# A change to a kernel

A Trainium2 kernel in Tile. Each change is traced through the code before it is run; then its result is given, and at the end why.

## The inputs

From the reference program:

~~~python
kernel_name = 'mk_adj_resnorm_d4_adj_128_351ec7'
~~~

The reference program's inputs, by name, type and shape:

~~~text
x: float32 [4096, 128]
adj: float32 [4096, 4096]
L0_gnn_W: float32 [128, 128]
L0_gnn_a: float32 [256, 1]
L1_gnn_W0: float32 [3, 128, 256]
L1_gnn_b0: float32 [256]
L1_gnn_W1: float32 [3, 256, 128]
L1_gnn_b1: float32 [128]
L2_gnn_weight: float32 [128, 128]
L2_gnn_att_src: float32 [1, 4, 32]
L2_gnn_att_dst: float32 [1, 4, 32]
L2_gnn_bias: float32 [128]
L3_gnn_W_self: float32 [128, 128]
L3_gnn_W_neigh: float32 [128, 128]
~~~

## The kernel

This version passes the check below. Parts that the changes do not touch are left out, as marked.

~~~python
from collections import deque
from contextlib import ExitStack
import numpy as np
import concourse.bass as bass
import concourse.tile as tile
from concourse import mybir
from concourse.masks import make_identity
from concourse._compat import with_exitstack
F32 = mybir.dt.float32
BF16 = mybir.dt.bfloat16
I32 = mybir.dt.int32
AF = mybir.ActivationFunctionType
ALU = mybir.AluOpType
AX = mybir.AxisListType
PSUM = bass.MemoryType.PSUM
P = 128
IB = 512
TB = IB // P
WB = 2 * IB
OWN, OWN4 = 704, 576
LN_EPS = 1e-5
ALPHA = 0.2
E_MAX = 60.0
GAP = 64.0
@with_exitstack
def adj_resnorm_d4(ctx: ExitStack, tc: tile.TileContext, x_in, xT_in, adj, adjT, w0g, w0gT, a0, w1a, b1a,
                   w1b, b1b, w2, w2T, att_src, att_dst, b2, w3s, w3n, out):
    nc = tc.nc
    N, F = x_in.shape
    NT = N // P
    NB = N // IB
    NW = N // WB
    HID = w1a.shape[2]
    HH = HID // P
    H = att_src.shape[1]
    FO = F // H
    const = ctx.enter_context(tc.tile_pool(name="const", bufs=1))
    state = ctx.enter_context(tc.tile_pool(name="state", bufs=1))
    small = ctx.enter_context(tc.tile_pool(name="small", bufs=3))
    def load_const(src, shape, name):
        t = const.tile(shape, F32, name=name)
        nc.scalar.dma_start(t, src)
        return t
    x = state.tile([P, NT, F], F32, name="x")
    xT = state.tile([P, N], F32, name="xT")
# ... lines 46 to 53 left out
    ATS = load_const(att_src.rearrange("o h f -> (h f) o"), [P, 1], "ATS")
    ATD = load_const(att_dst.rearrange("o h f -> (h f) o"), [P, 1], "ATD")
    B2R = load_const(b2.to_broadcast([P, F]), [P, F], "B2R")
    W2S = const.tile([P, F + H], F32, name="W2S")
    nc.scalar.dma_start(W2S[:, 0:F], w2T)
    W3 = const.tile([P, 2, F], F32, name="W3")
    nc.scalar.dma_start(W3[:, 0, :], w3n)
    nc.scalar.dma_start(W3[:, 1, :], w3s)
    ident = const.tile([P, P], F32, name="ident")
    make_identity(nc, ident)
    eps = const.tile([P, 1], F32, name="eps")
    nc.vector.memset(eps, LN_EPS)
    ones = const.tile([P, 1], F32, name="ones")
    nc.vector.memset(ones, 1.0)
    rdeg = const.tile([P, NT], F32, name="rdeg")
    mv = const.tile([P, NT, 2], F32, name="mv")
    es = const.tile([P, NT, H], F32, name="es")
    cs = const.tile([P, NT, H], F32, name="cs")
    deg = const.tile([P, NT, NW + 1], F32, name="deg")
    flag = const.tile([1, 1], I32, name="flag")
    WD = const.tile([P, 96], F32, name="WD")
    selD = const.tile([96, H, P], BF16, name="selD")
    def later_constants(psum, name):
        with tc.tile_pool(name="setup", bufs=1) as pool:
            att = pool.tile([P, 2, H], F32, name="att")
# ... lines 79 to 84 left out
            pw = psum.tile([P, 2, H], F32, name=name)
# ... lines 86 to 89 left out
            rows = pool.tile([96, H], F32, name="rows")
# ... lines 91 to 93 left out
            mean = pool.tile([P, P], F32, name="mean")
            nc.vector.memset(mean, 1.0 / F)
            pw = psum.tile([P, 2 * F], F32, name=name)
            nc.tensor.matmul(pw, mean, W3.rearrange("p s f -> p (s f)"), start=True, stop=True)
            nc.vector.tensor_sub(W3.rearrange("p s f -> p (s f)"), W3.rearrange("p s f -> p (s f)"), pw)
    def chunk(pool, src, ib, c, name="chunk"):
        t = pool.tile([P, TB, IB], F32, name=name)
        nc.sync.dma_start(t, src[ib, c])
        return t
    def transpose4(pool, name, src):
        p = pool.tile([P, TB, P], F32, name=name)
        for k in range(TB):
            nc.tensor.transpose(p[:, k, :], src(k), ident)
        return p
    def stats(r, t):
        st = small.tile([P, 6], F32, name="st")
        nc.vector.bn_stats(st, r)
        nc.vector.bn_aggr(mv[:, t, :], st)
    def normalize(r, ts):
        s = small.tile([P, len(ts)], F32, name="rstd")
        nc.scalar.activation(s, mv[:, ts[0]:ts[-1] + 1, 1], AF.Sqrt, bias=eps)
        nc.vector.reciprocal(s, s)
        for k, t in enumerate(ts):
            nc.vector.tensor_scalar(r[:, k, :], r[:, k, :], mv[:, t, 0:1], s[:, k:k + 1],
                                    op0=ALU.subtract, op1=ALU.mult)
    def normalize_x(g, pool, name):
        normalize(x[:, g * TB:(g + 1) * TB, :], range(g * TB, (g + 1) * TB))
        p = transpose4(pool, name, lambda k: x[:, g * TB + k, :])
        nc.scalar.copy(xT[:, g * IB:(g + 1) * IB], p.rearrange("p k i -> p (k i)"))
    def layer0_general(ps_acc, ps_tr, ps_mm):
        nc.scalar.dma_start(xT, xT_in)
        nc.scalar.dma_start(x, x_in.rearrange("(t p) f -> p t f", p=P))
        with tc.tile_pool(name="g0", bufs=1) as l0:
            hw = state.tile([P, NT, F], F32, name="hw", tag="v")
            ep = l0.tile([P, N], F32, name="ep")
            em = l0.tile([P, N], F32, name="em")
            with tc.tile_pool(name="g0a", bufs=2) as l0a, tc.tile_pool(name="g0ld", bufs=4) as ld:
                u = l0a.tile([P, NT, 2], F32, name="u", bufs=1)
                for g in range(NB):
                    blk = slice(g * IB, (g + 1) * IB)
                    pT = ps_acc.tile([P, IB], F32, name="pacc")
                    nc.tensor.matmul(pT, W0, xT[:, blk], start=True, stop=True)
                    hwT = l0a.tile([P, IB], F32, name="hwT")
                    nc.scalar.copy(hwT, pT)
                    pn = ps_mm.tile([P, TB, F], F32, name="pmm")
# ... lines 139 to 142 left out
                    pu = ps_tr.tile([P, TB, 2], F32, name="ptr")
# ... lines 144 to 146 left out
                up = l0a.tile([P, NT, 2, 3], BF16, name="up", bufs=1)
                un = l0a.tile([P, NT, 2, 3], BF16, name="un", bufs=1)
# ... lines 149 to 154 left out
                sel = l0a.tile([6, 2, P], F32, name="sel", bufs=1)
# ... lines 156 to 158 left out
                for ib in range(NB):
                    pe = ps_acc.tile([6, IB], F32, name="pacc")
                    for c in range(NB):
                        a = chunk(ld, adjT, ib, c)
                        pos = l0a.tile([P, TB, IB], BF16, name="pos")
                        neg = l0a.tile([P, TB, IB], BF16, name="neg")
# ... lines 165 to 172 left out
                    parts = l0a.tile([6, IB], F32, name="parts")
                    nc.scalar.copy(parts, pe)
                    for s, e in ((0, ep), (1, em)):
                        pb = ps_mm.tile([P, IB], F32, name="pmm")
# ... lines 177 to 180 left out
                lo = l0a.tile([P, 2], F32, name="lo", bufs=1)
# ... lines 182 to 186 left out
            with tc.tile_pool(name="g0r", bufs=2) as l0r:
                for t in range(NT):
                    a = l0r.tile([P, N], F32, name="arow")
                    nc.sync.dma_start(a.rearrange("p (w i) -> p w i", w=NW), adj[:, t // 2, :, t % 2, :].rearrange("w p i -> p w i"))
                    s = l0r.tile([P, N], F32, name="s")
                    m = small.tile([P, 1], F32, name="m")
                    mq = small.tile([P, 4], F32, name="mq")
                    nc.vector.scalar_tensor_tensor(s, a, 0.0, ep, op0=ALU.is_gt, op1=ALU.mult)
                    for h in range(4):
                        q = slice(h * N // 4, (h + 1) * N // 4)
                        sn = l0r.tile([P, N // 4], F32, name="sn")
# ... lines 198 to 202 left out
                    z = small.tile([P, 1], F32, name="zr")
# ... lines 204 to 206 left out
                    gT = l0r.tile([P, NT, P], F32, name="gT", bufs=1)
                    po = ps_acc.tile([P, F], F32, name="pacc")
# ... lines 209 to 217 left out
    def layer0(ld, ps_acc, ps_tr, ps_mm):
        with tc.tile_pool(name="l0", bufs=1) as l0, tc.tile_pool(name="l0w", bufs=2) as l0w, \
                tc.tile_pool(name="l0k", bufs=3) as l0k, \
                tc.tile_pool(name="ps_den", bufs=2, space=PSUM) as ps_den:
            hw = state.tile([P, NT, F], F32, name="hw", tag="v")
            numT = state.tile([P, N], F32, name="numT", tag="yn")
            edges = xT
            u = l0.tile([P, NT, 2], F32, name="u")
            both = l0.tile([P, NT, 32], BF16, name="both")
            xp = l0.tile([P, NT, 32], BF16, name="xp")
            e = l0.tile([P, NT], F32, name="e")
            xe = l0.tile([P, NT], F32, name="xe")
            den = l0.tile([P, NT], F32, name="den")
            bad = l0.tile([P, NB * NB + 2], F32, name="bad")
            sel = l0.tile([P, 2], F32, name="sel")
# ... lines 233 to 238 left out
            def split3(dst, col, v):
                for part in range(3):
                    nc.vector.tensor_copy(dst[:, :, col + part], v)
                    if part < 2:
                        nc.vector.tensor_sub(v, v, dst[:, :, col + part])
            WA = l0.tile([P, F + 2], F32, name="WA")
            pw = ps_mm.tile([P, 2], F32, name="pmm")
# ... lines 246 to 248 left out
            for g in range(NB):
                tb = slice(g * TB, (g + 1) * TB)
                for half in range(2):
                    two = slice(g * TB + 2 * half, g * TB + 2 * half + 2)
                    pn = ps_mm.tile([P, 2, F + 2], F32, name="pmm")
# ... lines 254 to 260 left out
            def masks(a):
                pos = l0w.tile([P, TB, IB], BF16, name="pos", bufs=4)
                nc.vector.tensor_scalar(pos, a, 0.0, None, op0=ALU.is_gt)
                return pos
            def edge_sums(pe, pos, j, wgt, first, last):
                for k in range(TB):
                    nc.tensor.matmul(pe[32 * k:32 * k + 32, :], wgt[:, j * TB + k, :], pos[:, k, :],
                                     start=first, stop=last)
            def columns(parts):
                pc = ps_tr.tile([P, TB, 2], F32, name="ptr")
                for k in range(TB):
                    nc.tensor.matmul(pc[:, k, :], parts[:, k * P:(k + 1) * P], sel, start=True, stop=True)
                return pc
            def product(p, j, a, first, last):
                for k in range(TB):
                    nc.tensor.matmul(p, hw[:, j * TB + k, :], a[:, k, :], start=first and k == 0,
                                     stop=last and k == TB - 1)
            def diagonal(i, p, pe, a, pos):
                product(p, i, a, i == 0, True)
                edge_sums(pe, pos, i, xp, True, True)
                nc.scalar.copy(numT[:, i * IB:(i + 1) * IB], p)
                nc.scalar.copy(edges[:, i * IB:(i + 1) * IB], pe)
            def add(i, p, pe):
                for acc, part in ((numT, p), (edges, pe)):
                    blk = acc[:, i * IB:(i + 1) * IB]
                    nc.vector.tensor_add(blk, part, blk)
            def above(i, kept):
                p = ps_acc.tile([P, IB], F32, name="pacc")
                pe = ps_mm.tile([P, IB], F32, name="pmm")
                for n, (j, a) in enumerate(kept):
                    edge_sums(pe, masks(a), j, xp, n == 0, n == len(kept) - 1)
                    product(p, j, a, n == 0, n == len(kept) - 1)
                add(i, p, pe)
            rest = None
            kept = {}
            for i in range(NB):
                tb = slice(i * TB, (i + 1) * TB)
                p = None
                pe = ps_den.tile([P, IB], F32, name="pden")
# ... lines 300 to 302 left out
                for n, j in enumerate(order):
# ... lines 304 to 311 left out
                    junk = l0w.tile([P, TB, IB], BF16, name="junk", bufs=1)
# ... lines 313 to 317 left out
                    if j <= i and p is None and n > 0:
                        p = ps_acc.tile([P, IB], F32, name="pacc")
# ... lines 320 to 326 left out
                parts = l0w.tile([P, IB], F32, name="parts")
# ... lines 328 to 343 left out
            def finish(i):
                tb = slice(i * TB, (i + 1) * TB)
                nc.vector.tensor_add(den[:, tb], columns(edges[:, i * IB:(i + 1) * IB])[:, :, 1], den[:, tb])
                z = small.tile([P, TB], F32, name="z")
                nc.vector.tensor_scalar_max(z, den[:, tb], 1e-27)
                nc.vector.reciprocal(z, z)
                nc.vector.scalar_tensor_tensor(z, den[:, tb], 0.0, z, op0=ALU.is_gt, op1=ALU.mult)
                q = transpose4(ps_tr, "ptr", lambda k: numT[:, (i * TB + k) * P:(i * TB + k + 1) * P])
                for k in range(TB):
                    t = i * TB + k
                    nc.vector.scalar_tensor_tensor(x[:, t, :], q[:, k, :], z[:, k:k + 1], x[:, t, :],
                                                   op0=ALU.mult, op1=ALU.add)
                    stats(x[:, t, :], t)
                normalize_x(i, ps_tr, "ptr")
# ... lines 358 to 361 left out
            for i in range(NB - 3):
                p = None
                for j in range(i + 3, NB):
                    a = chunk(ld, adjT, i, j)
                    if p is None:
                        p = ps_acc.tile([P, IB], F32, name="pacc")
                        pe = ps_den.tile([P, IB], F32, name="pden")
                    edge_sums(pe, masks(a), j, xp, j == i + 3, j == NB - 1)
                    product(p, j, a, j == i + 3, j == NB - 1)
                    if i == 0 and j == i + 3:
                        late.pop(0)()
                        todo += late_done.pop(0)
                    elif todo:
                        finished.append(todo.pop(0))
                        finish(finished[-1])
                add(i, p, pe)
                todo.append(i)
                if late:
                    late.pop(0)()
                    todo += late_done.pop(0)
            for i in todo:
                finish(i)
                finished.append(i)
            total = small.tile([P, 2], F32, name="total")
            nc.vector.tensor_reduce(total[:, 0:1], bad, AX.X, ALU.add)
            nc.vector.tensor_scalar(total[:, 1:2], total[:, 0:1], 0.0, None, op0=ALU.not_equal)
            pb = ps_mm.tile([1, 2], F32, name="pmm")
            nc.tensor.matmul(pb, ones, total, start=True, stop=True)
            nc.vector.tensor_copy(flag, pb[:, 1:2])
        return finished
    def network(usual):
        with ExitStack() as whole:
            enter = lambda **kw: whole.enter_context(tc.tile_pool(reuse_waits="tile", **kw))
            with ExitStack() as first, ExitStack() as l1h_pool:
                ps_acc, ps_tr, ps_mm = [first.enter_context(tc.tile_pool(name=n, bufs=2, space=PSUM, reuse_waits="tile"))
                                        for n in ("ps_acc", "ps_tr", "ps_mm")]
                if not usual:
                    layer0_general(ps_acc, ps_tr, ps_mm)
                    finished = list(range(NB))
# ... lines 401 to 403 left out
                dv = state.tile([96, N], BF16, name="dv")
                l1w = l1h_pool.enter_context(tc.tile_pool(name="l1w", bufs=2, reuse_waits="tile"))
                l1h = l1h_pool.enter_context(tc.tile_pool(name="l1h", bufs=1, reuse_waits="tile"))
                W1A = l1h.tile([P, 3, HID], F32, name="W1A")
                nc.scalar.dma_start(W1A, w1a.rearrange("k p f -> p k f"))
                W1B = l1h.tile([P, 3 * HH, F], F32, name="W1B")
                nc.scalar.dma_start(W1B, w1b.rearrange("k (h p) f -> p (k h) f", p=P))
                def elu(dst, p, bias):
                    r = l1w.tile([P, IB], F32, name="elu_r")
                    n = l1w.tile([P, IB], F32, name="elu_n")
                    nc.scalar.activation(r, p, AF.Relu, bias=bias)
                    nc.vector.tensor_scalar(n, p, bias, 0.0, op0=ALU.add, op1=ALU.min)
                    nc.scalar.activation(n, n, AF.Exp)
                    nc.vector.scalar_tensor_tensor(dst, n, -1.0, r, op0=ALU.add, op1=ALU.add)
                def propagate(stationary, order=range(NB), beside=None):
                    for ib in range(NB):
                        p = ps_acc.tile([P, IB], F32, name="pacc")
                        for n, c in enumerate(order):
                            a = chunk(ld, adjT, ib, c)
                            for k in range(TB):
                                nc.tensor.matmul(p, stationary(c * TB + k), a[:, k, :], start=n == 0 and k == 0,
                                                 stop=n == NB - 1 and k == TB - 1)
                            if beside and n == 0:
                                beside(p, ib)
                        yield ib, slice(ib * IB, (ib + 1) * IB), p
                t1 = state.tile([P, NT, F], F32, name="t1", tag="yn")
                t1T = l1h.tile([P, N], F32, name="t1T")
                hT = l1h.tile([P, HH, N], F32, name="hT")
                wd = l1h.tile([P, HH, F], F32, name="wd")
                nc.vector.tensor_sub(wd, W1B[:, 0:HH, :], W1B[:, 2 * HH:3 * HH, :])
                w2x = l1h.tile([P, HH, F], F32, name="w2x")
                nc.vector.tensor_scalar_mul(w2x, W1B[:, 2 * HH:3 * HH, :], 2.0)
                for ib, blk, p in propagate(lambda jt: x[:, jt, :], finished):
                    nc.scalar.copy(t1T[:, blk], p)
                    q = transpose4(ps_tr, "ptr", lambda k: t1T[:, (ib * TB + k) * P:(ib * TB + k + 1) * P])
                    nc.vector.tensor_copy(t1[:, ib * TB:(ib + 1) * TB, :], q)
                v = state.tile([P, NT, F], F32, name="v")
                for ib, blk, p in propagate(lambda jt: t1[:, jt, :]):
                    t2T = l1w.tile([P, IB], F32, name="t2T")
                    nc.vector.scalar_tensor_tensor(t2T, p, 2.0, xT[:, blk], op0=ALU.mult, op1=ALU.subtract)
                    for hh in range(HH):
                        ph = ps_mm.tile([P, IB], F32, name="pmm")
# ... lines 446 to 448 left out
                    q = ps_tr.tile([P, TB, F], F32, name="ptr")
# ... lines 450 to 454 left out
                w = state.tile([P, NT, F], F32, name="w", tag="yn")
                h0T = xT
                def times_w1(p, ib):
                    for hh in range(HH):
                        nc.tensor.matmul(p, W1B[:, HH + hh, :], hT[:, hh, ib * IB:(ib + 1) * IB], start=False, stop=False)
                for ib, blk, p in propagate(lambda jt: v[:, jt, :], beside=times_w1):
                    lvT = l1w.tile([P, IB], F32, name="t2T")
                    nc.scalar.copy(lvT, p)
                    q = transpose4(ps_tr, "ptr", lambda k: lvT[:, k * P:(k + 1) * P])
                    nc.vector.tensor_copy(w[:, ib * TB:(ib + 1) * TB, :], q)
                    ph = ps_mm.tile([P, IB], F32, name="pmm")
                    for hh in range(HH):
                        nc.tensor.matmul(ph, wd[:, hh, :], hT[:, hh, blk], start=hh == 0, stop=hh == HH - 1)
                    nc.scalar.copy(h0T[:, blk], ph)
            ps_nd = enter(name="ps_nd", bufs=1, space=PSUM)
            ps_a = [enter(name="ps_a", bufs=1, space=PSUM)]
            ps_p = enter(name="ps_p", bufs=1, space=PSUM)
            ps_x = enter(name="ps_x", bufs=1, space=PSUM)
            hc = state.tile([P, NT, H, FO], F32, name="hc", tag="v")
            y = xT.rearrange("p (t f) -> p t f", f=F)
            first_sums = ExitStack()
            ps_first = first_sums.enter_context(tc.tile_pool(name="ps_first", bufs=1, space=PSUM, reuse_waits="tile"))
            l2w = enter(name="l2w", bufs=1)
            def block_end(ib, p):
                blk = slice(ib * IB, (ib + 1) * IB)
                tb = slice(ib * TB, (ib + 1) * TB)
                oT = l2w.tile([P, IB], F32, name="oT", tag="z")
                rn = l2w.tile([P, 2, IB], F32, name="rn", tag="nd")
                r, n = rn[:, 0, :], rn[:, 1, :]
                nc.vector.tensor_add(oT, p, h0T[:, blk])
                nc.vector.tensor_scalar(n, oT, B1B, 0.0, op0=ALU.add, op1=ALU.min)
                nc.scalar.activation(n, n, AF.Exp)
                nc.scalar.activation(r, oT, AF.Relu, bias=B1B)
                nc.vector.scalar_tensor_tensor(oT, n, -1.0, r, op0=ALU.add, op1=ALU.add)
                yield
                q = transpose4(ps_x, "px", lambda k: oT[:, k * P:(k + 1) * P])
                yield
                nc.vector.tensor_add(x[:, tb, :], q, x[:, tb, :])
                for t in range(ib * TB, (ib + 1) * TB):
                    stats(x[:, t, :], t)
                s = small.tile([P, TB], F32, name="rstd")
                m = small.tile([P, TB], F32, name="mean")
                nc.scalar.activation(s, mv[:, tb, 1], AF.Sqrt, bias=eps)
                nc.vector.reciprocal(s, s)
                nc.vector.scalar_tensor_tensor(m, mv[:, tb, 0], -1.0, s, op0=ALU.mult, op1=ALU.mult)
                for k in range(TB):
                    r = x[:, ib * TB + k, :]
                    nc.scalar.activation(r, r, AF.Identity, bias=m[:, k:k + 1], scale=s[:, k:k + 1])
                yield
                q = transpose4(ps_x, "px", lambda k: x[:, ib * TB + k, :])
                yield
                nc.scalar.copy(xT[:, blk], q.rearrange("p k i -> p (k i)"))
                nc.scalar.activation(m[:, 0:1], m[:, 0:1], AF.Exp, scale=0.0)
                nc.gpsimd.tensor_tensor(x[:, tb, :], x[:, tb, :], B2R[:, None, :].to_broadcast([P, TB, F]), ALU.add)
                for half in range(2):
                    two = slice(ib * TB + 2 * half, ib * TB + 2 * half + 2)
                    pn = ps_x.tile([P, 2, F + H], F32, name="px")
                    for k in range(2):
                        t = ib * TB + 2 * half + k
                        nc.tensor.matmul(pn[:, k, :], xT[:, t * P:(t + 1) * P], W2S, start=True, stop=True)
                    yield
                    nc.scalar.activation(cs[:, two, :], pn[:, :, F:F + H], AF.Exp, scale=0.2)
                    nc.scalar.activation(es[:, two, :], pn[:, :, F:F + H], AF.Exp, scale=0.8)
                    for k in range(2):
                        t = ib * TB + 2 * half + k
                        nc.vector.tensor_mul(hc[:, t], pn[:, k, 0:F].rearrange("p (h f) -> p h f", f=FO),
                                             cs[:, t, :][:, :, None].to_broadcast([P, H, FO]))
                ended.append(ib)
            def block_targets(ib):
                blk = slice(ib * IB, (ib + 1) * IB)
                pd = ps_x.tile([96, IB], F32, name="px")
                nc.tensor.matmul(pd, WD, xT[:, blk], start=True, stop=True)
                yield
                nc.scalar.activation(pd, pd, AF.Exp, scale=-0.8)
                nc.scalar.copy(dv[:, blk], pd)
                yield
                nc.vector.tensor_sub(pd, pd, dv[:, blk])
                nc.scalar.copy(dv[32:64, blk], pd[32:64, :])
                nc.scalar.copy(dv[64:96, blk], pd[64:96, :])
                nc.vector.tensor_sub(pd[64:96, :], pd[64:96, :], dv[64:96, blk])
                nc.scalar.copy(dv[64:96, blk], pd[64:96, :])
            def weights(nt, head, den):
                return cs[:, nt, head:head + 1].to_broadcast([P, FO]) if den else hc[:, nt, head, :]
            class Pass:
                def __init__(self, blocks, heads):
                    self.blocks, self.heads = blocks, heads
                    self.parts = [(h, b) for h in heads for b in blocks]
                    self.wide = len(blocks) == 2
                    self.mp, self.half = blocks[0] // 2, blocks[0] % 2
                    self.D, self.made = None, 0
                    self.sums = ps_nd
                def load(self, nt):
                    if self.wide:
                        if nt % 2 == 0:
                            self.a2 = ld.tile([P, 2, WB], F32, name="chunk")
                            nc.sync.dma_start(self.a2, adj[self.mp, nt // 2])
                        a = self.a2[:, nt % 2, :]
                        ap = ps_a[nt % len(ps_a)].tile([P, WB], F32, name="a")
                    else:
                        if nt % 4 == 0:
                            self.a2 = ld.tile([P, 2, WB], F32, name="chunk").rearrange("p r (t i) -> p r t i", t=2)
                            for r in range(2):
                                nc.sync.dma_start(self.a2[:, r], adj[self.mp, nt // 2 + r, :, :, self.half * IB:(self.half + 1) * IB])
                        if nt % 2 == 0:
                            self.ap2 = ps_a[nt // 2 % 2].tile([P, WB], F32, name="a").rearrange("p (t i) -> p t i", t=2)
                            s = self.mp + self.half
                            for k in range(2):
                                nc.scalar.activation(self.ap2[:, k, :], self.a2[:, nt // 2 % 2, k, :], AF.Copy,
                                                     accum_out=deg[:, nt + k, s:s + 1])
                        return self.a2[:, nt // 2 % 2, nt % 2, :], self.ap2[:, nt % 2, :]
                    nc.scalar.activation(ap, a, AF.Copy, accum_out=deg[:, nt, self.mp:self.mp + 1])
                    return a, ap
                def targets(self, parts=range(4)):
                    if self.D is None:
                        self.D = l2w.tile([P, 4, IB], F32, name="D", bufs=2)
                    size = 2 if self in passes[2:4] else 1
                    for some in (parts[i:i + size] for i in range(0, len(parts), size)):
                        ds = []
                        for q, (pool, name) in zip(some, ((ps_x, "px"), (ps_p, "pp"))):
                            head, block = self.parts[q]
                            ds.append(pool.tile([P, IB], F32, name=name))
                            nc.tensor.matmul(ds[-1], selD[:, head, :], dv[:, block * IB:(block + 1) * IB], start=True, stop=True)
                        yield
                        for q, d in zip(some, ds):
                            nc.scalar.copy(self.D[:, q, :], d)
                            self.made += 1
                def step(self, nt, a, ap):
                    assert self.made == 4
                    tau = l2w.tile([P, 4, IB], F32, name="tau", bufs=4)
                    tau2 = l2w.tile([P, 4, IB], F32, name="tau2", bufs=4)
                    n = 2 if self.wide else 1
                    flat = lambda t: t.rearrange("p q i -> p (q i)")
                    for q in range(0, 4, n):
                        head = self.parts[q][0]
                        nc.vector.scalar_tensor_tensor(flat(tau[:, q:q + n]), flat(self.D[:, q:q + n]),
                                                       es[:, nt, head:head + 1], ap, op0=ALU.max, op1=ALU.mult)
                    if self.wide:
                        t, t2 = flat(tau), flat(tau2)
                        nc.vector.tensor_tensor(t2[:, 0:OWN], t[:, 0:OWN], ap[:, 0:OWN], ALU.mult)
                        nc.gpsimd.tensor_tensor(t2[:, OWN:WB], t[:, OWN:WB], a[:, OWN:WB], ALU.mult)
                        nc.gpsimd.tensor_tensor(t2[:, WB:2 * WB], t[:, WB:2 * WB], a, ALU.mult)
                    else:
                        own = OWN4 // 2
                        rep = lambda v, q: v[:, None, :].to_broadcast([P, q, v.shape[1]])
                        nc.vector.tensor_tensor(tau2[:, 0:2, 0:own], tau[:, 0:2, 0:own], rep(ap[:, 0:own], 2), ALU.mult)
                        nc.gpsimd.tensor_tensor(tau2[:, 0:2, own:IB], tau[:, 0:2, own:IB], rep(a[:, own:IB], 2), ALU.mult)
                        nc.gpsimd.tensor_tensor(tau2[:, 2:4, :], tau[:, 2:4, :], rep(a, 2), ALU.mult)
                    return tau, tau2
                def product(self, is_den, nt, r):
                    if nt == 0 and is_den:
                        self.den = self.sums.tile([P, IB], F32, name="den")
                    elif nt == 0:
                        self.num = self.sums.tile([P, IB], F32, name="num")
                    acc = self.den if is_den else self.num
                    for q, (head, _) in enumerate(self.parts):
                        nc.tensor.matmul(acc[32 * q:32 * q + 32, :], weights(nt, head, is_den), r[:, q, :],
                                         start=nt == 0, stop=nt == NT - 1)
                    if nt == NT - 1:
                        if is_den:
                            self.nd = (acc3[:, 0:WB].rearrange("p (q i) -> p q i", q=2) if self is passes[1]
                                       else l2w.tile([P, 2, IB], F32, name="nd"))
                        nc.scalar.copy(self.nd[:, int(is_den), :], acc)
                def finish(self):
                    q = transpose4(ps_x, "px", lambda k: self.nd[:, 1, k * P:(k + 1) * P])
                    yield
                    rd = small.tile([P, TB, 4], F32, name="rd")
                    nc.vector.reciprocal(rd, q.rearrange("p k (g f) -> p k g f", f=FO)[:, :, :, 0])
                    q = transpose4(ps_x, "px", lambda k: self.nd[:, 0, k * P:(k + 1) * P])
                    yield
                    z = l2w.tile([P, TB, 4, FO], F32, name="z")
                    nc.vector.tensor_mul(z.rearrange("p k q f -> p (k q) f"), q.rearrange("p k (g f) -> p (k g) f", f=FO),
                                         rd.rearrange("p k g -> p (k g)")[:, :, None].to_broadcast([P, TB * 4, FO]))
                    n, f = len(self.blocks), slice(self.heads[0] * FO, (self.heads[-1] + 1) * FO)
                    for i, b in enumerate(self.blocks):
                        xb = x[:, b * TB:(b + 1) * TB, f].rearrange("p k (h f) -> p k h f", f=FO)
                        eng = nc.vector if self is passes[-1] else nc.gpsimd
                        eng.tensor_tensor(xb, z.rearrange("p k (h b) f -> p k h b f", b=n)[:, :, :, i, :], xb, ALU.add)
                    yield
            def layer3_blocks(blocks):
                yield
                s = small.tile([P, 2 * TB], F32, name="rstd2")
                for j, b in enumerate(blocks):
                    q = transpose4(ps_x, "px", lambda k: x[:, b * TB + k, :])
                    yield
                    xb = l2w.tile([P, TB, P], F32, name="xb", tag="z")
                    nc.scalar.copy(xb, q)
                    for t in range(b * TB, (b + 1) * TB):
                        stats(x[:, t, :], t)
                    sj = s[:, j * TB:(j + 1) * TB]
                    nc.scalar.activation(sj, mv[:, b * TB:(b + 1) * TB, 1], AF.Sqrt, bias=eps)
                    nc.vector.reciprocal(sj, sj)
                    final = b == NB - 1
                    for half in range(2):
                        q = (ps_nd.tile([P, 2, 2, F], F32, name="den") if final and half else
                             ps_x.tile([P, 2, 2, F], F32, name="px"))
                        for k in range(2):
                            nc.tensor.matmul(q[:, k].rearrange("p s f -> p (s f)"), xb[:, 2 * half + k, :],
                                             W3.rearrange("p s f -> p (s f)"), start=True, stop=True)
                        yield
                        for k in range(2):
                            t = b * TB + 2 * half + k
                            scale = sj[:, 2 * half + k:2 * half + k + 1]
                            nc.scalar.activation(y[:, t, :], q[:, k, 0, :], AF.Copy, scale=scale)
                            if final:
                                nc.vector.tensor_scalar_mul(x[:, t, :], q[:, k, 1, :], scale)
                            else:
                                nc.scalar.activation(x[:, t, :], q[:, k, 1, :], AF.Copy, scale=scale)
            def layer3_product(blocks):
                first, last = blocks[0] == 0, blocks[-1] == NB - 1
                done = None
                for ib in range(NB):
                    parts = 2 if last and ib == NB - 1 else 1
                    n = IB // parts
                    for lo in range(0, IB, n):
                        blk = slice(ib * IB + lo, ib * IB + lo + n)
                        p = (ps_nd.tile([P, n], F32, name="num") if last and (ib + lo // n) % 2 else
                             ps_p.tile([P, n], F32, name="pp"))
                        for c in blocks:
                            if lo == 0:
                                a = chunk(ld, adjT, ib, c)
                            for k in range(TB):
                                end = c == blocks[-1] and k == TB - 1
                                nc.tensor.matmul(p, y[:, c * TB + k, :], a[:, k, lo:lo + n], start=c == blocks[0] and k == 0,
                                                 stop=end)
                                if done and k == 1:
                                    layer3_out(done)
                                    done = None
                                yield end
                        if first:
                            nc.scalar.copy(acc3[:, blk], p)
                        else:
                            nc.vector.tensor_add(acc3[:, blk], p, acc3[:, blk])
                        if last:
                            done = range((ib * IB + lo) // P, (ib * IB + lo + n) // P)
                        yield True
                if done:
                    layer3_out(done)
            def layer3_out(ts):
                q = ps_x.tile([P, len(ts), P], F32, name="px")
                o = l2w.tile([P, len(ts), F], F32, name="o", tag="tau", bufs=4)
                for k, t in enumerate(ts):
                    nc.tensor.transpose(q[:, k, :], acc3[:, t * P:(t + 1) * P], ident)
                for k, t in enumerate(ts):
                    nc.vector.scalar_tensor_tensor(o[:, k, :], q[:, k, :], rdeg[:, t:t + 1], x[:, t, :],
                                                   op0=ALU.mult, op1=ALU.add)
                    stats(o[:, k, :], t)
                s = small.tile([P, len(ts)], F32, name="rstd")
                m = small.tile([P, len(ts)], F32, name="mean")
                nc.scalar.activation(s, mv[:, ts[0]:ts[-1] + 1, 1], AF.Sqrt, bias=eps)
                nc.vector.reciprocal(s, s)
                nc.vector.scalar_tensor_tensor(m, mv[:, ts[0]:ts[-1] + 1, 0], -1.0, s, op0=ALU.mult, op1=ALU.mult)
                final = ts[-1] == NT - 1
                for k in range(len(ts)):
                    if final and k == 0:
                        nc.vector.tensor_scalar(o[:, k, :], o[:, k, :], s[:, k:k + 1], m[:, k:k + 1], op0=ALU.mult, op1=ALU.add)
                    else:
                        nc.scalar.activation(o[:, k, :], o[:, k, :], AF.Identity, bias=m[:, k:k + 1], scale=s[:, k:k + 1])
                dma = nc.sync if final else nc.scalar
                dma.dma_start(out[ts[0] * P:(ts[-1] + 1) * P, :].rearrange("(k p) f -> p k f", p=P), o)
            acc3 = state.tile([P, N], F32, name="acc3", tag="yn")
            with tc.manual_schedule(engines={mybir.EngineType.PE, mybir.EngineType.DVE, mybir.EngineType.Activation,
                                             mybir.EngineType.Pool}):
                chains = deque()
                pieces = deque()
                behind = deque()
                ended = []
                passes = [Pass([2 * mp, 2 * mp + 1], [2 * hp, 2 * hp + 1]) for mp in range(NW - 1) for hp in range(H // 2)]
                passes += [Pass([b], list(range(H))) for b in range(NB - 2, NB)]
                passes[0].sums = ps_first
                todo = deque((p, nt) for nt in range(NT) for p in passes[0:2])
                todo += [(p, nt) for p in passes[2:] for nt in range(NT)]
                ahead = None
                def one(queue):
                    while queue:
                        r = next(queue[0], None)
                        if r is not None or queue[0].gi_frame is not None:
                            return r
                        queue.popleft()
                    return True
                def start_product(blocks):
                    pieces.append(layer3_product(blocks))
                    return
                    yield
                def load():
                    nonlocal ahead
                    if todo and todo[0][0] is not passes[1]:
                        ahead = todo[0][0].load(todo[0][1])
                def step():
                    this, nt = todo.popleft()
                    assert nt // TB in ended
                    tau, tau2 = this.step(nt, *ahead)
                    behind.append((this, nt, tau, tau2))
                    if nt == NT - 1 and this is passes[0]:
                        chains.append(passes[2].targets())
                def num(this, nt, tau2):
                    this.product(False, nt, tau2)
                    if nt == NT - 1 and this is not passes[-1]:
                        if this is passes[0]:
                            first_sums.close()
                            ps_a.append(enter(name="ps_a2", bufs=1, space=PSUM))
                        chains.append(this.finish())
                        if this.heads[-1] == H - 1:
                            chains.append(layer3_blocks(this.blocks))
                            chains.append(start_product(this.blocks))
                        later = passes.index(this) + 2
                        if 2 < later < len(passes):
                            chains.append(passes[later].targets())
                def products():
                    if len(behind) > 2:
                        this, nt, _, tau2 = behind.popleft()
                        num(this, nt, tau2)
                    this, nt, tau, tau2 = behind.popleft()
                    this.product(True, nt, tau)
                    num(this, nt, tau2)
                    this, nt, tau, _ = behind[0]
                    this.product(True, nt, tau)
                for ib in range(NB):
                    early = ib == 1
                    p = ps_nd.tile([P, IB], F32, name="num") if early else ps_p.tile([P, IB], F32, name="pp")
                    cuts = [0, 2, 4, 6, 8] if ib < 4 else [0, 1, 2, 4, 5, 6, 8] if ib < 6 else [0, 2, 4, 5, 6, 8]
                    for first, last in zip(cuts, cuts[1:]):
                        ks = [(c, k) for c in range(first, last) for k in range(TB)]
                        for n, (c, k) in enumerate(ks):
                            if ib > 2 and n in (0, len(ks) // 2):
                                if n == 0:
                                    load()
                                step()
                            if k == 0:
                                a = chunk(ld, adjT, ib, c)
                            nc.tensor.matmul(p, w[:, c * TB + k, :], a[:, k, :], start=c == 0 and k == 0,
                                             stop=c == NB - 1 and k == TB - 1)
                            if n + 1 in (len(ks) // 2, len(ks)) or ib <= 2 and k % 2:
                                one(chains)
                        if last == NB:
                            end = block_end(ib, p)
                            next(end)
                            chains.append(end)
                            chains.append(block_targets(ib))
                            if ib < 2:
                                chains += [this.targets(range(ib, 4, 2)) for this in passes[0:2]]
                        if ib > 2:
                            products()
                load()
                credit = 0.0
                wait = False
                while todo:
                    step()
                    if wait:
                        wait = bool(pieces) and not one(pieces)
                    held = NB - 1 not in ended
                    if not held:
                        load()
                    if todo[0] == (passes[1], NT - 1):
                        while passes[2].made < 4:
                            one(chains)
                    one(chains)
                    if held:
                        load()
                    step()
                    if not pieces:
                        one(chains)
                    load()
                    products()
                    one(chains)
                    credit = min(credit + (2.0 if todo and todo[0][0].wide else 3.4), 6.0) if pieces else 0.0
                    while credit >= 1.0 and pieces and not wait:
                        credit -= 1.0
                        wait = one(pieces)
                this, nt, _, tau2 = behind.popleft()
                num(this, nt, tau2)
                nc.vector.tensor_reduce(rdeg, deg, AX.X, ALU.add)
                nc.vector.tensor_scalar_max(rdeg, rdeg, 1.0)
                nc.vector.reciprocal(rdeg, rdeg)
                for chain in (this.finish(), layer3_blocks(this.blocks)):
                    for _ in chain:
                        one(pieces)
                while pieces:
                    one(pieces)
            for _ in layer3_product(this.blocks):
                pass
    network(True)
    with tc.If(nc.values_load(flag[0:1, 0:1], min_val=0, max_val=P) != 0):
        network(False)
def kernel(x, adj, L0_gnn_W, L0_gnn_a, L1_gnn_W0, L1_gnn_b0, L1_gnn_W1, L1_gnn_b1, L2_gnn_weight,
# ... lines 839 to 841 left out
    x, adj = np.asarray(x), np.asarray(adj)
    def blocks(v, rows, cols):
        return v.reshape(v.shape[0] // rows, rows // P, P, v.shape[1] // cols, cols).transpose(3, 0, 2, 1, 4)
    column_blocks = lambda v: np.asarray(v).reshape(-1, P).T
    host = {
        "x": x, "xT": x.T, "adj": blocks(adj, 2 * P, 2 * IB), "adjT": blocks(adj.T, IB, IB),
        "w0g": L0_gnn_W, "w0gT": np.asarray(L0_gnn_W).T, "a0": column_blocks(L0_gnn_a),
        "w1a": L1_gnn_W0, "b1a": column_blocks(L1_gnn_b0), "w1b": L1_gnn_W1, "b1b": column_blocks(L1_gnn_b1),
        "w2": L2_gnn_weight, "w2T": np.asarray(L2_gnn_weight).T, "att_src": L2_gnn_att_src,
        "att_dst": L2_gnn_att_dst, "b2": np.asarray(L2_gnn_bias)[None, :], "w3s": L3_gnn_W_self, "w3n": L3_gnn_W_neigh,
    }
    nc = bacc.Bacc("TRN2", target_bir_lowering=False, num_devices=1)
    arrays, args = {}, []
    for name, value in host.items():
        v = np.ascontiguousarray(value)
        arrays[f"in_{name}"] = v
        args.append(nc.dram_tensor(f"in_{name}", v.shape, mybir.dt.from_np(v.dtype), kind="ExternalInput").ap())
    args.append(nc.dram_tensor("out_0", x.shape, mybir.dt.from_np(x.dtype), kind="ExternalOutput").ap())
# ... lines 860 to 864 left out
~~~

## The check

Each version is built for the chip and then run in the instruction-level simulator with its race detector on. The run must end, and the outputs must be finite and agree with the reference within bounds. A version can fail by a data race, a semaphore race, a deadlock, NaN or inf, wrong values, a read of memory that it has not written, or a refusal by the build. The simulator fills memory that was never written with NaN and refuses most reads of bytes that still belong to an earlier tile. Tile gives a tile its slot at its first write; tiles of one tag take their slots in the order in which the code first writes them, while other ready work may be reordered; a deadlock over slots is found when the kernel is built. The race detector takes semaphore waits and drains, with what follows from them, as order. Queue order serves between TensorE's matmuls and transposes, except in the row-tile case below; on another engine it does not order a compute instruction's write after an earlier compute instruction's read, whatever the distance. It also counts as data races, when nothing orders them, two engines on one PSUM bank and 32-partition quadrant, reads included; two matmuls from different row tiles of one tiling mode into one bank and quadrant; and two Pool instructions in which different Q7 cores both read or both write the same 16 partitions, the cores being counted from each operand's start partition. A wait on an engine's compute instruction covers its earlier compute instructions. Most reads of SBUF or PSUM bytes last written under another tensor's name are refused, padding included.

## Change 1, to the kernel above

~~~diff
--- before.py
+++ after.py
@@ -590,7 +590,8 @@
                                                        es[:, nt, head:head + 1], ap, op0=ALU.max, op1=ALU.mult)
                     if self.wide:
                         t, t2 = flat(tau), flat(tau2)
-                        nc.vector.tensor_tensor(t2[:, 0:OWN], t[:, 0:OWN], ap[:, 0:OWN], ALU.mult)
+                        only = self is passes[1] and NB - 1 in ended
+                        nc.vector.tensor_tensor(t2[:, 0:OWN], t[:, 0:OWN], (a if only else ap)[:, 0:OWN], ALU.mult)
                         nc.gpsimd.tensor_tensor(t2[:, OWN:WB], t[:, OWN:WB], a[:, OWN:WB], ALU.mult)
                         nc.gpsimd.tensor_tensor(t2[:, WB:2 * WB], t[:, WB:2 * WB], a, ALU.mult)
                     else:
@@ -615,14 +616,19 @@
                                        else l2w.tile([P, 2, IB], F32, name="nd"))
                         nc.scalar.copy(self.nd[:, int(is_den), :], acc)
                 def finish(self):
-                    q = transpose4(ps_x, "px", lambda k: self.nd[:, 1, k * P:(k + 1) * P])
+                    more = (ps_p, "pp") if self in passes[0:2] else (ps_nd, "den") if self is passes[-1] else None
+                    turn = lambda pool, name, i: transpose4(pool, name, lambda k: self.nd[:, i, k * P:(k + 1) * P])
+                    q = turn(ps_x, "px", 1)
+                    if more:
+                        qn = turn(*more, 0)
                     yield
                     rd = small.tile([P, TB, 4], F32, name="rd")
                     nc.vector.reciprocal(rd, q.rearrange("p k (g f) -> p k g f", f=FO)[:, :, :, 0])
-                    q = transpose4(ps_x, "px", lambda k: self.nd[:, 0, k * P:(k + 1) * P])
-                    yield
+                    if not more:
+                        qn = turn(ps_x, "px", 0)
+                        yield
                     z = l2w.tile([P, TB, 4, FO], F32, name="z")
-                    nc.vector.tensor_mul(z.rearrange("p k q f -> p (k q) f"), q.rearrange("p k (g f) -> p (k g) f", f=FO),
+                    nc.vector.tensor_mul(z.rearrange("p k q f -> p (k q) f"), qn.rearrange("p k (g f) -> p (k g) f", f=FO),
                                          rd.rearrange("p k g -> p (k g)")[:, :, None].to_broadcast([P, TB * 4, FO]))
                     n, f = len(self.blocks), slice(self.heads[0] * FO, (self.heads[-1] + 1) * FO)
                     for i, b in enumerate(self.blocks):
@@ -644,14 +650,18 @@
                     nc.scalar.activation(sj, mv[:, b * TB:(b + 1) * TB, 1], AF.Sqrt, bias=eps)
                     nc.vector.reciprocal(sj, sj)
                     final = b == NB - 1
+                    qs = []
                     for half in range(2):
-                        q = (ps_nd.tile([P, 2, 2, F], F32, name="den") if final and half else
-                             ps_x.tile([P, 2, 2, F], F32, name="px"))
+                        pool, name = ((ps_nd, "den") if final else (ps_p, "pp") if blocks[0] == 0 else (ps_x, "px"))
+                        q = (pool if half else ps_x).tile([P, 2, 2, F], F32, name=name if half else "px")
                         for k in range(2):
                             nc.tensor.matmul(q[:, k].rearrange("p s f -> p (s f)"), xb[:, 2 * half + k, :],
                                              W3.rearrange("p s f -> p (s f)"), start=True, stop=True)
+                        qs.append((half, q))
+                        if half == 0 and (final or blocks[0] == 0):
+                            continue
                         yield
-                        for k in range(2):
+                        for half, q, k in [(half, q, k) for half, q in qs for k in range(2)]:
                             t = b * TB + 2 * half + k
                             scale = sj[:, 2 * half + k:2 * half + k + 1]
                             nc.scalar.activation(y[:, t, :], q[:, k, 0, :], AF.Copy, scale=scale)
@@ -659,6 +669,7 @@
                                 nc.vector.tensor_scalar_mul(x[:, t, :], q[:, k, 1, :], scale)
                             else:
                                 nc.scalar.activation(x[:, t, :], q[:, k, 1, :], AF.Copy, scale=scale)
+                        qs.clear()
             def layer3_product(blocks):
                 first, last = blocks[0] == 0, blocks[-1] == NB - 1
                 done = None
@@ -756,6 +767,8 @@
                         if this.heads[-1] == H - 1:
                             chains.append(layer3_blocks(this.blocks))
                             chains.append(start_product(this.blocks))
+                            if this is passes[1]:
+                                chains.append(block_targets(NB - 1))
                         later = passes.index(this) + 2
                         if 2 < later < len(passes):
                             chains.append(passes[later].targets())
@@ -789,7 +802,8 @@
                             end = block_end(ib, p)
                             next(end)
                             chains.append(end)
-                            chains.append(block_targets(ib))
+                            if ib < NB - 1:
+                                chains.append(block_targets(ib))
                             if ib < 2:
                                 chains += [this.targets(range(ib, 4, 2)) for this in passes[0:2]]
                         if ib > 2:
~~~

### Trace

1. The diff in order.
 - `step`: for `passes[1]` once block 7 has ended, the DVE multiply reads SBUF `a` instead of PSUM `ap`.
 - `finish`: for `passes[0:2]` the numerator transpose goes to `ps_p` "pp", for the last pass to `ps_nd` "den"; one yield goes away there.
 - `layer3_blocks`: for blocks [0,1] (pp) and for the final block (den), both halves' matmuls are issued before one yield; copies follow from the list `qs`.
 - `num`: after `passes[1]`, `block_targets(NB - 1)` is queued between `start_product` and `passes[3].targets()`.
 - Block loop: `block_targets(7)` is no longer queued there.

2. Sizes. `cuts` end at 8, so NB = 8, N = 4096, NT = 32, NW = 4. The pairing of four heads per narrow pass gives H = 4, FO = 32. `passes` has six wide ones and two narrow ones; `passes[1]` is blocks [0,1], heads [2,3].

3. `step` operand. `ahead` holds the pair `(a, ap)` loaded for `passes[0]`; `load()` skips when `todo[0][0] is passes[1]`, so `passes[1]` sees the same pair. `nc.gpsimd.tensor_tensor(..., a, ALU.mult)` in the same step already reads that chunk. `ap` is `AF.Copy` of `a`, so the values are the same; columns 0:704 were written by the DMA. Both inputs start at partition 0, so the two-SBUF-input quadrant rule is met. This hunk is sound.

4. Moved `block_targets(7)`: who touches its bytes? It reads `xT[:, 3584:4096]`. `y` is a view of `xT`, and `layer3_blocks([0,1])` writes `y[:, 0:8, :]`, columns 0 to 1023. There is no overlap, and the tensor name is the same. `dv` block 7 is needed only by the targets of the last pass, far later. The data are right; what remains is its effect on the timing of the chains.

5. `finish` in pp. `[P, 4, 128]` F32 is 2 KiB, one bank. Is pp free for `passes[0].finish`? The loop `while passes[2].made < 4: one(chains)` has emitted the copies of the `passes[2]` targets beforehand, and no piece exists yet. The same holds for `passes[1].finish` and for `layer3_blocks([0,1])`, since `start_product` comes after them in `chains`. Those uses close. For the last pass, den is read out by `nc.scalar.copy(self.nd[:, int(is_den), :], acc)` before `finish` writes a new den tile.

6. Does another chain use pp once pieces exist? `passes[3].targets()` has `size = 2`, because `self in passes[2:4]`, so each pair allocates `(ps_x, "px"), (ps_p, "pp")`. `layer3_product([0,1])` has `last` false, so every accumulator is `ps_p.tile([P, n], F32, name="pp")`. `ps_p` has `bufs=1`: one slot. An accumulator takes 2 blocks × TB = 8 matmuls, with a yield after each. The question is whether a pair of targets falls inside those eight.

7. The old schedule, as a check of the counting. Steps in the block loop: ib 3 gives 8, ib 4 and 5 give 12 each, ib 6 and 7 give 10 each, in all 52; 12 of 64 remain, so six iterations of `while todo`. Call the chain calls X1 (after the first step), X2 (only `if not pieces`), X3 (after `products`).
 In iteration 6, `products` does the last `num` of `passes[0]`; X3 starts its `finish`. Iteration 7: X1, X2 the second and third yields; `products` queues the chains of `passes[1]`; X3 starts `passes[1].finish`. Iteration 8: X1, X2, then X3 the first yield of `layer3_blocks`. Iterations 9 and 10 take its six further yields. Iteration 11: X1 ends it, runs `start_product` and the first pair of targets. X2 is skipped; X3 issues the copies and the second pair. Only then does the first piece open its accumulator. Both pairs come before it in TensorE order, so the old code has no cycle.

8. The new schedule. Iteration 6: X3 is the first yield of `passes[0].finish`. Iteration 7: X1 is the second; X2 ends it with nothing queued; X3 is the first yield of `passes[1].finish`. Iteration 8: X1 its second; X2 the initial yield of `layer3_blocks`; X3 the transposes of block 0. Iteration 9: X1 both halves; X2 copies and the transposes of block 1; X3 both halves. Iteration 10: X1 ends it, `start_product` appends the piece, and, since it returns at once, `one` goes on into `block_targets(7)` up to its first yield. X2 is skipped, because `pieces` is not empty. X3 reaches its second yield.
 Then `credit = min(0 + 2.0, 6.0)`: two pieces, so matmuls 1 and 2 of 8 go into the pp accumulator with `start` on the first; it stays open.

9. Iteration 11, X1: `block_targets(7)` runs its tail and ends; `one` pops it and continues into `passes[3].targets()`. That issues a matmul into px and then one into a new pp tile. The slot belongs to the accumulator of step 8, which can be released only after its matmuls 3 to 8 and `nc.scalar.copy(acc3[:, blk], p)`. Those matmuls are issued later on TensorE.

10. Can TensorE take them first? `tc.manual_schedule(engines={mybir.EngineType.PE, ...})` keeps the code's order for PE, and tiles of one tag are first written in code order. The Trainium skill's tensor-engine page says that matmuls stay in program order, only weight loads being pulled ahead. So the targets' matmul waits for the release of the accumulator, and the accumulator waits for matmuls behind it on the same queue: a cycle.

11. Does the exact call matter? `block_targets` adds two chain calls after `start_product`, with two or so pieces issued between; whether `start_product` ran at X1, X2 or X3, the first pair meets an accumulator with 2 of its 8 matmuls done. The `wait` flag holds back pieces only, never chains, so it does not help.

12. Remaining place: the final `layer3_blocks` holds px and den at once and copies both after one yield; px is not taken again by that chain before the copies. Pieces there use pp, and `layer3_out` runs only from a product with `last`, later. Nothing there comes earlier than step 9.

13. Weighing: operands, bytes and values of the change hold, but the inserted chain moves the targets of `passes[3]` into an open accumulator on the single pp slot. That cycle is fixed by the code's order, so the forecast is a deadlock over slots, which the build should find.

Verdict before the run: it deadlocks (chance of passing: 5 in 100).

### Result

The version deadlocked.

~~~text
DeadlockException: Deadlock detected!
Tile pp_5965 (needed by I-5966, InstMatmult from kernel.py::576) is waiting for a slot of tag 'pp' (without tag= or offset=, a tile's tag is its name) of pool 'ps_p' (bufs=1); all of that tag's slots are held by pp_5943.
Tile chunk_6099 (needed by I-6100, InstDMACopy from kernel.py::550) is waiting for a slot of tag 'chunk' (without tag= or offset=, a tile's tag is its name) of pool 'ld' (bufs=5); all of that tag's slots are held by chunk_5944, chunk_5974, chunk_6020, chunk_6040, chunk_6060.
If the tiles on a line above must be live at the same time, raise bufs= for their tag or give some of them another tag.
  line 874, in kernel: with tile.TileContext(nc) as tc:
~~~

## Trying a fix

Steps 6, 9 and 10 found it: pp_5965, written by the matmul of line 576 in `targets`, needs the single `ps_p` slot held by the open accumulator pp_5943; the chunk line follows from the stall. The patch keeps `passes[3]` off `pp`, whatever the chain timing.

~~~diff
--- before.py
+++ after.py
@@ -568,5 +568,5 @@
                     if self.D is None:
                         self.D = l2w.tile([P, 4, IB], F32, name="D", bufs=2)
-                    size = 2 if self in passes[2:4] else 1
+                    size = 2 if self is passes[2] else 1
                     for some in (parts[i:i + size] for i in range(0, len(parts), size)):
                         ds = []
~~~

With `size` 1, `zip` pairs each part of `passes[3]` with `ps_x` alone, so no chain takes `pp` once a piece exists; `passes[2]` still pairs before the first piece. The four parts now need two more chain calls, against about 16 iterations before `passes[3]` steps, so `made == 4` should hold. `px` is copied before each reuse, and block 7 of `dv` is needed only by the last pass. A fault in the hidden final chains is the remaining risk. Chance of passing: 88 in 100.

The patched version passed the check.

The run confirms that the cycle over `pp` is gone and that no second fault was behind it; it was not run on a chip. The patch cures the fault for the check and gives up only the paired targets of `passes[3]`. Queueing those targets ahead of `start_product` is another place, untested. Of the "about 16 iterations", counted from the queueing, about 12 remain once the targets start at iteration 11.

## Why change 1 failed

The rule comes from the code: with `bufs=1` and PE listed in `manual_schedule`, a `pp` tile opened inside an unfinished accumulation waits for matmuls queued behind its own. In the earlier kernel, both pairs of `passes[3]` were issued before the first piece. Four yields fewer brought `start_product` three chain calls earlier, and the moved `block_targets(NB - 1)` came between it and the targets. The insertion decides: `start_product` runs at X1 in both versions, and without the inserted chain both pairs would still be issued before the first piece.

On a chip. The build stops while the instructions are being ordered, so no program exists and nothing reaches a chip.

The trace in hindsight. Steps 8 and 9 decided it, and they hold: the new yields recount to `start_product` at iteration 10, two matmuls issued, then the first pair of `passes[3]` at iteration 11. Step 7's recount holds as well. Step 10 read the meaning of `manual_schedule` from its name and argument; the stop over a held `pp` slot bears that out. The trace did not foresee the `chunk` line, which follows from the same cycle. The moved `block_targets`, the transposes in `pp` and `den` and the final `layer3_blocks` stand unchanged in the patched version, whose pass agrees with steps 4, 5 and 12.

To carry over. When a change inserts or moves a chain, or adds or removes yields, in chains interleaved with a piecewise accumulation, recount which chain call meets an open accumulator. Check whether that chain first writes a tile of the accumulator's tag while all of the tag's slots are held, on an engine whose fixed order puts the rest of the accumulation behind that write.
